# A change to a kernel

A Trainium2 kernel in raw Bass. Each change is traced through the code before it is run; then its result is given, and at the end why.

## The inputs

From the reference program:

~~~python
kernel_name = 'mk_gnn_ffn_d4_gnn_r32_7aec33'
~~~

The reference program's inputs, by name, type and shape:

~~~text
x: float32 [3125, 256]
src: int32 [53125]
dst: int32 [53125]
edge_attr_3: float32 [53125, 3]
edge_weight: float32 [53125]
L0_gnn_W_neigh: float32 [256, 256]
L0_gnn_W_self: float32 [256, 256]
L0_gnn_b_self: float32 [256]
L0_ffn_attention_mask: float32 [8, 1, 1, 128]
L0_ffn_wr: float32 [256, 1]
L0_ffn_br: float32 [1]
L0_ffn_w1: float32 [256, 1024]
L0_ffn_b1: float32 [1024]
L0_ffn_w2: float32 [1024, 256]
L0_ffn_b2: float32 [256]
L1_gnn_W: float32 [256, 256]
L1_gnn_a_src: float32 [8, 32]
L1_gnn_a_dst: float32 [8, 32]
L1_gnn_edge_W: float32 [256, 3]
L1_gnn_edge_b: float32 [256]
L1_gnn_bias: float32 [256]
L1_ffn_gate_w: float32 [256, 8]
L1_ffn_gate_b: float32 [8]
L1_ffn_w1: float32 [8, 256, 1024]
L1_ffn_b1: float32 [8, 1024]
L1_ffn_w2: float32 [8, 1024, 256]
L1_ffn_b2: float32 [8, 256]
L2_gnn_weight_l: float32 [256, 256]
L2_gnn_bias_l: float32 [256]
L2_gnn_weight_r: float32 [256, 256]
L2_gnn_bias_r: float32 [256]
L2_ffn_gamma: float32 [256]
L2_ffn_beta: float32 [256]
L2_ffn_Wr: float32 [256, 8]
L2_ffn_br: float32 [8]
L2_ffn_W1: float32 [8, 256, 512]
L2_ffn_b1: float32 [8, 512]
L2_ffn_W2: float32 [8, 512, 256]
L2_ffn_b2: float32 [8, 256]
L3_gnn_W1: float32 [256, 128]
L3_gnn_b1: float32 [128]
L3_gnn_W2: float32 [128, 256]
L3_gnn_b2: float32 [256]
L3_ffn_W1: float32 [256, 1024]
L3_ffn_b1: float32 [1024]
L3_ffn_Wg: float32 [1024, 8]
L3_ffn_bg: float32 [8]
L3_ffn_Wd: float32 [8, 1024, 256]
L3_ffn_bd: float32 [8, 256]
~~~

## The kernel

This version passes the check below. Parts that the changes do not touch are left out, as marked.

~~~python
import concourse.bass as bass
from concourse import mybir
from concourse.bass import ds
from contextlib import ExitStack
F32, I32, U32 = mybir.dt.float32, mybir.dt.int32, mybir.dt.uint32
ALU, ACT, AX = mybir.AluOpType, mybir.ActivationFunctionType, mybir.AxisListType
P = 128
NODES, D = 3125, 256
EDGES = 53125
NT = 26
ROWS = NT * P
FULL = NODES // P
REST = NODES - FULL * P
ET = 416
# ... lines 15 to 19 left out
LN_FIRST = 12
LANES = 4
BF16 = mybir.dt.bfloat16
ST = 25
# ... lines 24 to 31 left out
def tensors(nc, g, stack):
    def sb(name, shape, dt=F32):
        return stack.enter_context(nc.sbuf_tensor(g.tag + name, shape, dt))
    g.x = sb("x_nodes", [P, NT, D])
    g.xn = sb("xn_nodes", [P, NT, D])
# ... lines 37 to 48 left out
    g.eps = sb("eps", [P, 1])
    g.stats = sb("ln_stats", [P, NT, 6])
    g.mv = sb("ln_mean_var", [P, NT, 2])
    g.rstd = sb("ln_rstd", [P, NT])
# ... lines 53 to 57 left out
    g.weights = nc.dram_tensor("edge_weights", (CELLS * SRC, 1), F32).ap()
    g.weights_in = [nc.alloc_semaphore(f"weights_in{k}") for k in range(LANES)]
    g.ps = [stack.enter_context(nc.psum_tensor(f"bank{b}", [P, 512], F32)) for b in range(8)]
# ... lines 61 to 67 stand in the diff
        df = stack.enter_context(nc.sbuf_tensor(g.tag + "dst_f", [P, ET], F32))
        first = stack.enter_context(nc.sbuf_tensor(g.tag + "pair_first", [1, ET // 2, 2], F32))
        of_pair = lambda v: v.rearrange("o (p k) -> o p k", k=2)[:, :, 0:1]
        block = stack.enter_context(nc.Block(g.tag + "load_graph"))
        @block.sync
        def _(sp):
# ... lines 74 to 82 stand in the diff
            nc.gpsimd.iota(g.iota[:, :], [[1, 2 * P]], base=0, channel_multiplier=0,
                           allow_small_or_imprecise_dtypes=True).then_inc(consts, 1)
# ... lines 85 to 108 left out
        def _(pe):
            pe.wait_ge(win, 2)
            pe.wait_ge(consts, 7)
            nc.tensor.matmul(g.ps[0][:, 0:ET], g.ones[0:1, :], first[0:1, :, :].rearrange("o p k -> o (p k)"), start=True, stop=True).then_inc(win_sum, 1)
def landed(eng, lanes, t):
    eng.wait_ge(lanes[t % LANES], 16 * (t // LANES + 1))
def place_counts(nc, g, pool, lo, hi):
    for t in range(lo, hi):
        if t >= LANES:
            landed(pool, g.counts_in, t - LANES)
        nc.gpsimd.indirect_dma_start(g.counts, bass.IndirectOffsetOnAxis(ap=g.cell[:, t:t + 1].bitcast(U32), axis=0),
                                     g.repeats[:, t:t + 1], None).then_inc(g.counts_in[t % LANES], 16)
def place_weights(nc, g, pool, lo, hi):
    for t in range(lo, hi):
        if t >= LANES:
            landed(pool, g.weights_in, t - LANES)
        nc.gpsimd.indirect_dma_start(g.weights, bass.IndirectOffsetOnAxis(ap=g.share_cell[:, t:t + 1].bitcast(U32), axis=0),
                                     g.shares[:, t:t + 1], None).then_inc(g.weights_in[t % LANES], 16)
def place_weights_beside(nc, g, pool, lo, hi, signal, first, steps):
# ... lines 128 to 134 stand in the diff
        shift = stack.enter_context(nc.sbuf_tensor(g.tag + "ln_shift", [P, NT], F32))
        block = stack.enter_context(nc.Block(g.tag + "layer_norm"))
        halves, BY_ACT = ((0, LN_FIRST), (LN_FIRST, NT)), LN_FIRST + 4
        @block.vector
# ... lines 139 to 144 stand in the diff
                    nc.vector.bn_aggr(g.mv[:, t, :], g.stats[:, t, :]).then_inc(aggr, 1)
            def invert(h):
                lo, hi = halves[h]
                dve.wait_ge(root, h + 1)
# ... lines 149 to 160 left out
        def _(act):
# ... lines 162 to 172 left out
            act.wait_ge(shifted, 2)
            normalize(LN_FIRST, BY_ACT)
        @block.sync
# ... lines 176 to 187 stand in the diff
        nc.scalar.activation(idx[:, h * H:(h + 1) * H], g.srcc[:, ds(U * i + h * H, H)], ACT.Copy).then_inc(copied, 1)
def copy_next_indices(nc, g, act, i, h, idx, copied, used):
    act.wait_ge(used, U * i + (h + 2) * H)
    nc.scalar.activation(idx[:, (1 - h) * H:(2 - h) * H], g.srcc[:, ds(U * i + (h + 1) * H, H)], ACT.Copy).then_inc(copied, 1)
# ... lines 192 to 200 left out
def turn_sums(nc, g, name, chunks, den_t=None, den=None):
    with ExitStack() as stack:
        turned, back = nc.alloc_semaphore(g.tag + name + "_turned"), [nc.alloc_semaphore(g.tag + name + f"_back{k}") for k in range(2)]
        block = stack.enter_context(nc.Block(g.tag + name + "_turn_sums"))
# ... lines 205 to 216 left out
        def _(dve):
            for t in range(0, NT, 2):
                dve.wait_ge(turned, t + 1)
                last = nc.vector.tensor_copy(acc[:, t * W:(t + 1) * W], g.ps[t % 4][:, 0:W])
                if den is not None:
                    last = nc.vector.tensor_copy(den[:, t, :], g.ps[t % 4][:, W:W + HEADS])
                last.then_inc(back[0], 1)
            dve.wait_ge(back[0], NT // 2)
# ... lines 225 to 233 left out
def project(nc, g, name, weights, bias, width, stage, finish, chunks=2, meanwhile=None):
    K = len(weights)
    with ExitStack() as stack:
        sem = lambda n: nc.alloc_semaphore(g.tag + name + n)
        staged = [sem(f"_staged{k}") for k in range(K)]
        turned, lhs_ready, product, used = sem("_turned"), sem("_lhs_ready"), sem("_product"), sem("_used")
        rows = stack.enter_context(nc.sbuf_tensor(g.tag + name + "_rows", [P, 2, K, chunks * P], F32))
        lhs = stack.enter_context(nc.sbuf_tensor(g.tag + name + "_lhs", [P, 2, K * chunks * P], F32))
        block = stack.enter_context(nc.Block(g.tag + name))
# ... lines 243 to 248 left out
        def _(sp):
            if meanwhile is not None:
                meanwhile(sp)
        @block.gpsimd
        def _(pool):
            if any(who == "pool" for who, f in stage):
                with nc.gpsimd.Fori(0, NT // 2) as i:
                    for s in range(2):
                        staging(pool, "pool", 2 * i + s, s)
# ... lines 258 to 315 left out
def load_weights(nc, g, name, pairs):
    with ExitStack() as stack:
        loaded = nc.alloc_semaphore(g.tag + name + "_loaded")
        block = stack.enter_context(nc.Block(g.tag + name + "_load"))
        @block.sync
        def _(sp):
            for dst, src in pairs:
                sp.dma_start(dst, src).then_inc(loaded, 16)
            sp.wait_ge(loaded, 16 * len(pairs))
def loads(nc, g, name, pairs):
    loaded = nc.alloc_semaphore(g.tag + name + "_loaded")
    def run(sp):
        for dst, src in pairs:
            sp.dma_start(dst, src).then_inc(loaded, 16)
        sp.wait_ge(loaded, 16 * len(pairs))
    return run
def rows_in(w, c=P):
# ... lines 333 to 344 stand in the diff
NG0 = ET // G0
KEYS = 1
def layer0_sums(nc, g, a, table, w_self, b_self, inv):
    key_bytes = nc.dram_tensor("key_bytes", (3, ET * P), BF16).ap()
    with ExitStack() as stack:
        sem = lambda n: nc.alloc_semaphore(g.tag + "sum_" + n)
# ... lines 351 to 353 left out
        zeroed, weights_in, shared = sem("weights_zeroed"), sem("weights_in"), sem("shared")
        cleared, negated, far, hot, summed, added, rows_in_, row_key, stored, step, numbered, last_seen, lined, spread, ones_cast = (sem(n) for n in (
            "cleared", "negated", "far", "hot", "tile_summed", "tile_added", "rows_in", "row_key", "stored", "step", "numbered", "last_seen", "lined", "spread", "ones_cast"))
        matched, counted, turned, lifted, product, used, done = (sem(n) for n in (
            "matched", "counted", "turned", "lifted", "product", "used", "done"))
        zeros = sb("zeros", [P, SRC // 2])
# ... lines 360 to 370 left out
        block = stack.enter_context(nc.Block(g.tag + "sum_edges"))
# ... lines 372 to 400 left out
        def _(pool):
            nc.gpsimd.iota(own[:, :], [[1, ET]], base=NODES, channel_multiplier=0, allow_small_or_imprecise_dtypes=True).then_inc(numbered, 1)
            for t in range(ET):
                if t >= U:
                    pool.wait_ge(summed, (t - U) // 2 + 1)
                nc.gpsimd.indirect_dma_start(rows[:, t % U, :], None, table,
                                             bass.IndirectOffsetOnAxis(ap=g.srcc[:, t:t + 1].bitcast(U32), axis=0)).then_inc(gathered[t % U], 16)
# ... lines 408 to 597 left out
        product, added = nc.alloc_semaphore(g.tag + "nb_product"), nc.alloc_semaphore(g.tag + "nb_added")
        block = stack.enter_context(nc.Block(g.tag + "neighbours"))
        @block.tensor
        def _(pe):
            for t in range(NT):
                if t >= 8:
                    pe.wait_ge(added, t - 7)
                for c in range(2):
                    last = nc.tensor.matmul(g.ps[t % 8][:, 0:D], g.acct[:, c, t * P:(t + 1) * P], w_neigh[:, c, :], start=(c == 0), stop=(c == 1))
                last.then_inc(product, 1)
        @block.vector
        def _(dve):
            for t in range(NT):
                dve.wait_ge(product, t + 1)
                nc.vector.scalar_tensor_tensor(out=g.x[:, t, :], in0=g.ps[t % 8][:, 0:D], scalar=inv[:, t:t + 1], in1=g.x[:, t, :],
                                               op0=ALU.mult, op1=ALU.add).then_inc(added, 1)
            dve.wait_ge(added, NT)
class NormTurn:
    def __init__(self, nc, g, name, stack, xnt):
        self.nc, self.g, self.xnt = nc, g, xnt
        self.stat, self.aggr, self.root, self.inv, self.shifted, self.by_act, self.by_dve, self.turned, self.placed = (nc.alloc_semaphore(g.tag + name + n) for n in (
            "_stat", "_aggr", "_root", "_inv", "_shifted", "_by_act", "_by_dve", "_turned", "_placed"))
        self.shift = stack.enter_context(nc.sbuf_tensor(g.tag + name + "_shift", [P, NT], F32))
        self.halves = ((0, LN_FIRST), (LN_FIRST, NT))
        self.bank = lambda t: g.ps[6 + t % 2][:, 0:D]
    def normed(self, eng, t):
        if t < LN_FIRST:
            eng.wait_ge(self.by_act, t + 1)
        else:
            eng.wait_ge(self.by_dve, t - LN_FIRST + 1)
# ... lines 628 to 649 left out
    def vector(self, dve):
# ... lines 651 to 668 left out
        dve.wait_ge(self.inv, 2)
        for t in range(LN_FIRST, NT):
            nc.vector.tensor_scalar(g.xn[:, t, :], g.x[:, t, :], g.mv[:, t, 0:1], g.rstd[:, t:t + 1],
                                    ALU.subtract, ALU.mult).then_inc(self.by_dve, 1)
# ... lines 673 to 680 stand in the diff
def layer0_ffn(nc, g, a, table):
    scratch = nc.dram_tensor("score_scratch", (ROWS,), F32).ap()
    with ExitStack() as stack:
        sb = lambda n, s: stack.enter_context(nc.sbuf_tensor(g.tag + n, s, F32))
        wr, br = sb("wr_rows", [P, D]), sb("br", [P, 1])
        w1, b1, w2, b2 = sb("l0_w1", [P, 2, H0]), sb("l0_b1", [P, H0 // P]), sb("l0_w2", [P, H0 // P, D]), sb("l0_b2", [P, D])
        scores, gate, srow, xnt = sb("scores", [P, NT]), sb("gate", [P, NT]), sb("score_row", [P, ROWS]), g.acct
        weights = [(wr[:, :], across(a.l0f_wr)), (br[:, :], across(a.l0f_br)), (w1[:, :, :], rows_in(a.l0f_w1)),
                   (b1[:, :], a.l0f_b1_cols), (w2[:, :, :], rows_in(a.l0f_w2)), (b2[:, :], a.l0f_b2.to_broadcast([P, D]))]
        G = 2 * P
        NF = H0 // P
# ... lines 692 to 697 left out
            before = s2.enter_context(nc.sbuf_tensor(g.tag + "before", [P, P], F32))
# ... lines 699 to 701 left out
            loaded, front = sem("loaded"), NormTurn(nc, g, "mod_front", s2, xnt)
# ... lines 703 to 713 left out
            def _(sp):
                for dst, src in weights:
                    sp.dma_start(dst, src).then_inc(loaded, 16)
                sp.wait_ge(copied, 1)
                sp.dma_start(scratch.rearrange("(t p) -> t p", p=P), score_rows[:, :]).then_inc(stored, 16)
                sp.wait_ge(stored, 16)
                sp.dma_start(srow[:, :], across(scratch)).then_inc(across_in, 16)
# ... lines 721 to 837 left out
        alpha, bias = sb("alpha", [P, ET, HEADS]), sb("bias", [P, D])
        dst = g.acc[:, :, :].rearrange("p t d -> p (t d)")[:, 0:CE + 2].bitcast(I32)
# ... lines 840 to 854 left out
            stat, aggr, root, inv, shifted, by_dve, by_act = (sem(n) for n in ("stat", "aggr", "root", "inv", "shifted", "normed_dve", "normed_act"))
# ... lines 856 to 1024 left out
        sem = lambda n: nc.alloc_semaphore(g.tag + "s_" + n)
# ... lines 1026 to 1032 left out
        dst, onehot_t = sb("dst_across", [P, PARTS, Q * P], I32), sb("onehot_t", [P, 4, 2, P])
# ... lines 1034 to 1037 left out
        block = stack.enter_context(nc.Block(g.tag + "edge_scores"))
        hflat = hs[:, :, :].rearrange("p t d -> p (t d)")
        @block.gpsimd
        def _(pool):
            for t in range(ET):
                if t >= U and t % Q == 0:
                    pool.wait_ge(put[t // Q % PARTS], 16 * (t // U))
                nc.gpsimd.indirect_dma_start(rows[:, t % U, :], None, htable,
                                             bass.IndirectOffsetOnAxis(ap=g.srcc[:, t:t + 1].bitcast(U32), axis=0)).then_inc(gathered[t % U], 16)
# ... lines 1047 to 1092 left out
        def _(act):
            for t in range(ET):
                act.wait_ge(encoded, t + 1)
                if t >= 4:
                    act.wait_ge(mixed, t - 3)
                nc.scalar.activation(enc[:, t % 4, :], g.ps[t % 4][:, 0:D], ACT.Relu).then_inc(relued, 1)
# ... lines 1099 to 1154 left out
        sem = lambda n: nc.alloc_semaphore(g.tag + "m_" + n)
# ... lines 1156 to 1162 left out
        dist, same, before = sb("dist", [P, P], I32), sb("same_head", [P, P], I32), sb("chunk_mask", [P, 2, P])
        cand, cand2, carry, same_f, dist_f = sb("cand", [P, 2, P]), sb("cand2", [P, 2, P]), sb("carry", [P, 2]), sb("same_f", [P, P]), sb("dist_f", [P, P])
        goes_on = sb("goes_on", [P, 2, P])
        block = stack.enter_context(nc.Block(g.tag + "edge_softmax"))
# ... lines 1167 to 1170 left out
        def _(pool):
            nc.gpsimd.iota(dist[:, :], [[-1, P]], base=0, channel_multiplier=1).then_inc(diff, 1)
            place_weights(nc, g, pool, PLACED[2], PLACED[3])
# ... lines 1174 to 1221 left out
            def done(ins):
                count[0] += 1
                ins.then_inc(step, 1)
                dve.wait_ge(step, count[0])
# ... lines 1226 to 1287 left out
def weighted_sum(nc, g, kept, weight, bias):
    with ExitStack() as stack:
        sem = lambda n: nc.alloc_semaphore(g.tag + "w_" + n)
        sb = lambda n, s, d=F32: stack.enter_context(nc.sbuf_tensor(g.tag + "w_" + n, s, d))
        loaded = [sem(f"loaded{k}") for k in range(RG)]
        weighed, summed, added, cleared, negated, far, hot, blank, zeroed, biased, turned, raised = (sem(n) for n in (
            "weighed", "summed", "added", "cleared", "negated", "far", "hot", "blank", "counts_zeroed", "biased", "turned", "raised"))
        rows, part = sb("rows", [P, RG, Q, D]), sb("part", [P, 4, 2, D])
        onehot, dist, minus_local = sb("onehot", [P, 4, 3 * P]), sb("dist", [P, 2, 3 * P]), sb("minus_local", [P, ET])
        PAIRS = ET // 2
        sums = lambda p: g.ps[p % 4][:, :].rearrange("p (c n) -> p c n", c=2)
        no_edges = sb("no_edges", [P, CELLS], BF16)
        block = stack.enter_context(nc.Block(g.tag + "weighted_sum"))
# ... lines 1301 to 1313 left out
        def _(pool):
# ... lines 1315 to 1321 stand in the diff
                pe.wait_ge(hot, p + 1)
                if p >= 4:
                    pe.wait_ge(added, p - 3)
                pe.wait_ge(weighed, p + 1)
# ... lines 1326 to 1388 left out
E = 8
class Route:
    pass
def route(nc, g, name, logits, picks, capacity, slots, r, src, table, place=None):
    with ExitStack() as stack:
        sem = lambda n: nc.alloc_semaphore(g.tag + name + n)
        sb = lambda n, s, d=F32: stack.enter_context(nc.sbuf_tensor(g.tag + name + n, s, d))
        step, masks, counted, shifted, expd, table_stored, sorted_hot, scaled_hot, inverted = (sem(n) for n in (
            "_step", "_masks", "_counted", "_shifted", "_exp", "_table_stored", "_sorted_hot", "_scaled_hot", "_inverted"))
        T, S = r.tiles, 5 if r.weighs else 2
        room = g.acct[:, :, :].rearrange("p c n -> p (c n)").bitcast(BF16)
        piece = lambda k, lo, w: room[:, (k * (P + S * T) + lo) * NT:(k * (P + S * T) + lo + w) * NT].rearrange("p (t n) -> p t n", t=NT)
# ... lines 1401 to 1410 left out
        zeros, ni, nf, ends = sb("_zeros", [P, NT]), sb("_ni", [P, E], I32), sb("_nf", [P, E]), sb("_ends", [P, E])
        start, rowf, flag, start_row, tile_no, owner = sb("_start", [P, E]), sb("_rowf", [P, NT]), sb("_flag", [P, NT]), sb("_start_row", [P, NT]), sb("_tile_no", [1, 64]), sb("_owner", [1, 64])
        expt, z = sb("_expt", wide), sb("_z", [P, NT])
        block = stack.enter_context(nc.Block(g.tag + name))
# ... lines 1415 to 1417 left out
        def _(sp):
            sp.dma_start(table.rearrange("(t p) d -> p t d", p=P), src[:, :, :]).then_inc(table_stored, 16)
            sp.wait_ge(table_stored, 16)
# ... lines 1421 to 1457 left out
            def done(ins):
                count[0] += 1
                ins.then_inc(step, 1)
                dve.wait_ge(step, count[0])
# ... lines 1462 to 1562 left out
def new_route(nc, g, stack, name, picks, rows, weighs=False):
# ... lines 1564 to 1567 left out
    r.take, r.put, r.slot_weight = sb("_take", [P, rows // P], I32), sb("_put", [P, rows // P], I32), sb("_slot_weight", [P, rows // P])
    r.back = nc.dram_tensor(g.tag + name + "_back", (picks * ROWS + rows, D), F32).ap()
    return r
def clear_tiles(r, zeros):
    by_tile = r.back[0:ROWS, :].rearrange("(t p) d -> p t d", p=P)
    return [(by_tile[:, lo:min(lo + 8, NT), :], zeros.rearrange("p (t d) -> p t d", d=D)[:, 0:min(8, NT - lo), :]) for lo in range(0, NT, 8)]
def clear_pads(r, picks, zeros):
    return [(r.back[k * ROWS + lo:k * ROWS + hi, :], zeros[0:hi - lo, :]) for k in range(picks) for lo, hi in ((NODES, (FULL + 1) * P), ((FULL + 1) * P, ROWS))]
def take_rows(nc, r, table, rows, t):
# ... lines 1577 to 1594 stand in the diff
            for c, (lo, hi) in enumerate(chunks):
                dve.wait_ge(back_in[c], 16 * picks)
# ... lines 1597 to 1608 left out
def norm_gate(nc, g, name, wg, pairs, bias, logits, out, zeros, clears, gamma=None, beta=None, g_cols=None, b_cols=None, start=None, place=None):
# ... lines 1610 to 1612 left out
        sem = lambda n: nc.alloc_semaphore(g.tag + name + n)
        loaded, zero, cleared = sem("_loaded"), sem("_zero"), sem("_cleared")
        stat, aggr, root, inv, shifted, normed, scaled, widened = (sem(n) for n in (
            "_stat", "_aggr", "_root", "_inv", "_shifted", "_normed", "_scaled", "_widened"))
        turned, placed, product, lined, back, folded, summed, finished = (sem(n) for n in (
            "_turned", "_placed", "_product", "_lined", "_back", "_folded", "_summed", "_finished"))
        sb = lambda n, sh: stack.enter_context(nc.sbuf_tensor(g.tag + name + n, sh, F32))
        shift, line, small = sb("_shift", [P, NT]), sb("_line", [E, 2, 512]), sb("_small", [P, 2 * E])
# ... lines 1621 to 1779 left out
CAP, SLOTS, H1 = -(-5 * NODES // (4 * E)), 512, 1024
FILLED = CAP + CAP % 2
def layer1_ffn(nc, g, a, table):
    with ExitStack() as stack:
        sb = lambda n, s, d=F32: stack.enter_context(nc.sbuf_tensor(g.tag + n, s, d))
        wg, bg, logits = sb("gate_w", [P, 2, E]), sb("gate_b", [1, E]), sb("logits", [P, NT, E])
        r = new_route(nc, g, stack, "sw", 1, E * SLOTS, weighs=True)
# ... lines 1787 to 1794 stand in the diff
            sb2 = lambda n, s: s2.enter_context(nc.sbuf_tensor(g.tag + "e_" + n, s, F32))
            loaded = [sem(f"loaded{s}") for s in range(2)]
            stored = [sem(f"stored{s}") for s in range(2)]
# ... lines 1798 to 1804 stand in the diff
            block = s2.enter_context(nc.Block(g.tag + "experts"))
# ... lines 1806 to 1880 left out
            def _(dve):
# ... lines 1882 to 1887 left out
                def done(ins):
                    step[0] += 1
                    ins.then_inc(masked, 1)
                    dve.wait_ge(masked, step[0])
                for e in range(E):
                    s = e % 2
# ... lines 1894 to 1912 stand in the diff
                    for n in range(NR):
# ... lines 1914 to 1927 stand in the diff
        collect_rows(nc, g, "sw", r, 1, [g.acc])
H2 = 512
T2 = (2 * NODES + E * (P - 1)) // P
T2 += T2 % 2
def layer2_ffn(nc, g, a, table):
    with ExitStack() as stack:
# ... lines 1934 to 1942 left out
        with ExitStack() as s2:
            sb2 = lambda n, s: s2.enter_context(nc.sbuf_tensor(g.tag + n, s, F32))
            gamma, beta, wr, br, logits = sb2("gamma", [P, D]), sb2("beta", [P, D]), sb2("wr", [P, 2, E]), sb2("br", [1, E]), sb2("logits", [P, NT, E])
            g_cols, b_cols = sb2("gamma_cols", [P, 2]), sb2("beta_cols", [P, 2])
            ready = nc.alloc_semaphore(g.tag + "mo_weights_loaded")
            held = weights + [(b1, across(a.l2f_b1)), (b2, across(a.l2f_b2))]
            def load_experts(sp):
                for dst, src in held:
                    sp.dma_start(dst, src).then_inc(ready, 16)
# ... lines 1952 to 1958 stand in the diff
            IN, OUT = 8, 4
            loaded = [sem(f"loaded{s}") for s in range(IN)]
            stored = [sem(f"stored{s}") for s in range(OUT)]
            turned, xt_ready, hidden, biased, active, turned_h, ht_ready, product, copied = (sem(n) for n in (
# ... lines 1963 to 1967 left out
            def _(pool):
                for t in range(IN):
                    take_rows(nc, r, table, rows[:, t, :], t).then_inc(loaded[t], 16)
                for t in range(T2):
                    pool.wait_ge(copied, t + 1)
# ... lines 1973 to 1978 stand in the diff
            @block.tensor
# ... lines 1980 to 2087 left out
def layer3_ffn(nc, g, a, table):
    NF = H3 // P
    with ExitStack() as stack:
# ... lines 2091 to 2116 left out
                def _(pool):
                    nc.gpsimd.memset(zeros[:, :], 0.0).then_inc(blank, 1)
# ... lines 2119 to 2206 left out
        with ExitStack() as s2:
# ... lines 2208 to 2289 left out
            def _(pool):
                for t in range(IN):
                    take_rows(nc, r, table, rows[:, t, :], t).then_inc(loaded[t], 16)
                for t in range(T3):
                    pool.wait_ge(copied, t + 3)
                    put_rows(nc, r, y[:, t % OUT, :], t).then_inc(stored[t % OUT], 16)
                    if t + IN < T3:
# ... lines 2297 to 2304 stand in the diff
    with ExitStack() as stack:
# ... lines 2306 to 2313 stand in the diff
        first = a.dst_row[1:1 + ET * P].rearrange("(t n) -> t n", n=P)[:, 0:2]
        rest = NODES - whole * P
# ... lines 2316 to 2334 stand in the diff
            pool.wait_ge(numbered, 1)
            nc.gpsimd.iota(idx[0:rest, 0, :], [[0, 2]], base=whole * P, channel_multiplier=1).then_inc(numbered, 1)
            pool.wait_ge(stored, 16)
            pool.wait_ge(listed, 16 * (WT - whole))
# ... lines 2339 to 2349 stand in the diff
                    rows = g.xn[:, s, c * P:(c + 1) * P] if s < whole else extra[:, s - whole, c * P:(c + 1) * P]
                    for j in range(4):
                        if h == 1 and s == 0:
                            pe.wait_ge(lifted, 4 * c + j + 1)
                        last = nc.tensor.matmul(g.ps[4 * c + j][:, 0:w], rows, weights[:, i % S, j * w:(j + 1) * w], start=(s == 0), stop=(s == WT - 1))
                        if s == WT - 1 and not (c == 1 and j == 3):
                            last.then_inc(done, 1)
# ... lines 2357 to 2362 stand in the diff
                        act.wait_ge(done, 7 * h + b + 1)
                    else:
                        act.wait_ge(used, WT * (h + 1))
                    at = h * half + b % 4 * w
# ... lines 2367 to 2372 stand in the diff
            dve.wait_ge(biased, 2)
def layer2_sums(nc, g, wl, wr):
    with ExitStack() as stack:
        turned, placed, product, added = (nc.alloc_semaphore(g.tag + "o_" + n) for n in ("turned", "placed", "product", "added"))
        xnt = stack.enter_context(nc.sbuf_tensor(g.tag + "o_xnt", [P, 4, 2, P], F32))
        block = stack.enter_context(nc.Block(g.tag + "layer2_sums"))
# ... lines 2379 to 2385 stand in the diff
                if t >= 4:
# ... lines 2387 to 2405 left out
        def _(act):
            for t in range(ST):
                act.wait_ge(turned, t + 1)
                if t >= 4:
                    act.wait_ge(product, t - 3)
                nc.scalar.activation(xnt[:, t % 4, :, :], g.ps[t % 4][:, 0:D].rearrange("p (c n) -> p c n", c=2), ACT.Copy).then_inc(placed, 1)
        @block.vector
        def _(dve):
            for t in range(ST):
                dve.wait_ge(product, t + 1)
                nc.vector.tensor_tensor(g.x[:, t, :], g.x[:, t, :], g.ps[4 + t % 4][:, 0:D], ALU.add).then_inc(added, 1)
            dve.wait_ge(added, ST)
def layer2_gnn(nc, g, a, table):
# ... lines 2419 to 2427 stand in the diff
    return nc.scalar.activation(parts[:, 0, lo:hi], values[:, lo:hi], ACT.Copy)
# ... lines 2429 to 2434 left out
class Front:
    def __init__(self, nc, g, a, stack, k):
# ... lines 2437 to 2585 left out
    def __init__(self, nc, g, stack, k):
        sem = lambda n: nc.alloc_semaphore(g.tag + "mid_" + n)
        self.nc, self.g, self.k = nc, g, k
        self.turned, self.added, self.scaled, self.shifted, self.relued, self.high, self.rested, self.middle, self.low = (sem(n) for n in (
            "turned", "added", "scaled", "shifted", "relued", "high", "rested", "middle", "low"))
        self.rest = k.out[:, 0:8 * C3].rearrange("p (s d) -> p s d", s=2)
        self.span = lambda b: (4 * b * C3, min(4 * b + 4, ST) * C3)
        self.owners_ready, self.owners_count = None, 0
# ... lines 2594 to 2721 left out
        def _(pool):
            lead.gpsimd(pool)
# ... lines 2724 to 2736 left out
def layer3_gnn(nc, g, a, table):
    with ExitStack() as stack:
# ... lines 2739 to 2749 left out
        with ExitStack() as s2:
            product, placed = nc.alloc_semaphore(g.tag + "end_product"), nc.alloc_semaphore(g.tag + "end_placed")
            block = s2.enter_context(nc.Block(g.tag + "gcn_end"))
            @block.tensor
            def _(pe):
                for t in range(ST):
                    if t >= 8:
                        pe.wait_ge(placed, t - 7)
                    nc.tensor.matmul(g.ps[t % 8][:, 0:D], out[:, t * P:(t + 1) * P], w2[:, :], start=True, stop=True).then_inc(product, 1)
            @block.vector
            def _(dve):
                for t in range(ST):
                    dve.wait_ge(product, t + 1)
# ... lines 2763 to 2777 stand in the diff
    with ExitStack() as stack:
# ... lines 2779 to 2791 stand in the diff
    v = {k: _np.asarray(x) for k, x in inputs.items()}
    pad = _np.full(ET * P - EDGES, 3199, _np.int32)
# ... lines 2794 to 2835 left out
~~~

## The check

Each version is built for the chip and then run in the instruction-level simulator with its race detector on. The run must end, and the outputs must be finite and agree with the reference within bounds. A version can fail by a data race, a semaphore race, a deadlock, NaN or inf, wrong values, a read of memory that it has not written, or a refusal by the build. The simulator fills memory that was never written with NaN and refuses most reads of bytes that still belong to an earlier tile.

## Change 1, to the kernel above

~~~diff
--- before.py
+++ after.py
@@ -61,7 +61,9 @@
 def load_graph(nc, g, a):
     with ExitStack() as stack:
         sem = lambda n: nc.alloc_semaphore(g.tag + n)
-        x_cleared, x_loaded, idx_loaded = sem("x_cleared"), sem("x_loaded"), sem("idx_loaded")
+        x_cleared, idx_loaded = sem("x_cleared"), sem("idx_loaded")
+        g.x_cuts = (0, 6, LN_FIRST, FULL)
+        g.x_in = [sem(f"x_in{k}") for k in range(3)]
         consts, ident0, win = sem("consts"), sem("ident_cleared"), sem("win_ready")
         win_sum, step = sem("win_sum"), sem("window_step")
         wi = stack.enter_context(nc.sbuf_tensor(g.tag + "window_tile", [1, ET], I32))
@@ -74,9 +76,9 @@
             sp.dma_start(g.dstc[:, :], a.dst_cols).then_inc(idx_loaded, 16)
             sp.dma_start(g.srcc[:, 0:ET], a.src_cols).then_inc(idx_loaded, 16)
             sp.wait_ge(x_cleared, 1)
-            sp.dma_start(g.x[:, 0:FULL, :], a.x[0:FULL * P, :].rearrange("(t p) d -> p t d", p=P)).then_inc(x_loaded, 16)
-            sp.dma_start(g.x[0:REST, FULL, :], a.x[FULL * P:NODES, :]).then_inc(x_loaded, 16)
-            sp.wait_ge(x_loaded, 32)
+            for lo, hi, piece in zip(g.x_cuts, g.x_cuts[1:], g.x_in):
+                sp.dma_start(g.x[:, lo:hi, :], a.x[lo * P:hi * P, :].rearrange("(t p) d -> p t d", p=P)).then_inc(piece, 16)
+            sp.dma_start(g.x[0:REST, FULL, :], a.x[FULL * P:NODES, :]).then_inc(g.x_in[-1], 16)
         @block.gpsimd
         def _(pool):
             nc.gpsimd.memset(g.ident[:, :], 0.0).then_inc(ident0, 1)
@@ -128,7 +130,7 @@
     for t in range(lo, hi):
         pool.wait_ge(signal, first + (t - lo) * steps // (hi - lo))
         place_weights(nc, g, pool, t, t + 1)
-def layer_norm(nc, g, table, meanwhile=None):
+def layer_norm(nc, g, table, meanwhile=None, arrived=None):
     with ExitStack() as stack:
         sem = lambda n: nc.alloc_semaphore(g.tag + n)
         stat, aggr, root, inv, shifted, normed, scaled, stored = (sem("ln_" + n) for n in ("stat", "aggr", "root", "inv", "shifted", "normed", "scaled", "stored"))
@@ -139,6 +141,8 @@
         def _(dve):
             def statistics(lo, hi):
                 for t in range(lo, hi):
+                    if arrived is not None:
+                        arrived(dve, t)
                     nc.vector.bn_stats(g.stats[:, t, :], g.x[:, t, :]).then_inc(stat, 1)
                 dve.wait_ge(stat, hi)
                 for t in range(lo, hi):
@@ -176,12 +180,14 @@
         def _(sp):
             if meanwhile is not None:
                 meanwhile(sp)
-            sp.wait_ge(normed, NT - BY_ACT)
-            sp.wait_ge(scaled, BY_ACT)
-            if table is None:
-                return
-            sp.dma_start(table.rearrange("(t p) d -> p t d", p=P), g.xn[:, :, :]).then_inc(stored, 16)
-            sp.wait_ge(stored, 16)
+            by_tile = table.rearrange("(t p) d -> p t d", p=P)
+            pieces = ((0, 6), (6, LN_FIRST), (LN_FIRST, 21), (21, NT))
+            for lo, hi in pieces:
+                sp.wait_ge(scaled, min(hi, BY_ACT))
+                if hi > BY_ACT:
+                    sp.wait_ge(normed, hi - BY_ACT)
+                sp.dma_start(by_tile[:, lo:hi, :], g.xn[:, lo:hi, :]).then_inc(stored, 16)
+            sp.wait_ge(stored, 16 * len(pieces))
 def copy_indices(nc, g, act, i, idx, copied, used):
     for h in range(2):
         act.wait_ge(used, U * i + (h + 1) * H)
@@ -333,12 +339,18 @@
     return w.rearrange("(c p) n -> p c n", p=c)
 def across(v):
     return v.rearrange("(o n) -> o n", o=1).to_broadcast([P, v.shape[0]])
+def x_arrived(g):
+    def wait(dve, t):
+        for lo, hi, piece in zip(g.x_cuts, g.x_cuts[1:], g.x_in):
+            if t == lo:
+                dve.wait_ge(piece, 32 if hi == FULL else 16)
+    return wait
 def layer0_gnn(nc, g, a, table):
     with ExitStack() as stack:
         sb = lambda n, s: stack.enter_context(nc.sbuf_tensor(g.tag + n, s, F32))
         w_self, w_neigh, b_self, inv = sb("w_self", [P, 2, D]), sb("w_neigh", [P, 2, D]), sb("b_self", [1, D]), sb("inv_deg", [P, NT])
         layer_norm(nc, g, table, loads(nc, g, "l0g", [(w_self[:, :, :], rows_in(a.l0g_w_self_t)), (w_neigh[:, :, :], rows_in(a.l0g_w_neigh_t)),
-                                                      (b_self[:, :], a.l0g_b_self)]))
+                                                      (b_self[:, :], a.l0g_b_self)]), x_arrived(g))
         layer0_sums(nc, g, a, table, w_self, b_self, inv)
         layer0_neighbours(nc, g, w_neigh, inv)
 G0 = 8
@@ -673,8 +685,8 @@
     def place(self, dve, t):
         dve.wait_ge(self.turned, t + 1)
         self.nc.vector.tensor_copy(self.xnt[:, :, t * P:(t + 1) * P], self.bank(t).rearrange("p (c n) -> p c n", c=2)).then_inc(self.placed, 1)
-PLACED = (20, 130, 160, 250)
-COUNTED = (20, 40, 130, 360, 390)
+PLACED = (20, 150, 186, 222, 370, 386, 402)
+COUNTED = (105, 337, 371, 381)
 KEEP = max(1, int(0.5 * NODES)) - 1
 H0 = 1024
 NEG = -3.0e38
@@ -1315,7 +1327,7 @@
             nc.gpsimd.memset(no_edges[:, :], 0.0).then_inc(blank, 1)
             for t in range(ST):
                 nc.gpsimd.tensor_tensor(g.x[:, t, :], g.x[:, t, :], bias[:, :], ALU.add).then_inc(biased, 1)
-            place_weights_beside(nc, g, pool, PLACED[3], ET, summed, 1, PAIRS)
+            place_weights_beside(nc, g, pool, PLACED[3], PLACED[4], summed, 1, PAIRS)
         @block.tensor
         def _(pe):
             for p in range(PAIRS):
@@ -1577,18 +1589,27 @@
     return nc.gpsimd.indirect_dma_start(rows, None, table, bass.IndirectOffsetOnAxis(ap=r.take[:, t:t + 1].bitcast(U32), axis=0))
 def put_rows(nc, r, y, t):
     return nc.gpsimd.indirect_dma_start(r.back, bass.IndirectOffsetOnAxis(ap=r.put[:, t:t + 1].bitcast(U32), axis=0), y, None)
-def collect_rows(nc, g, name, r, picks, held):
+def collect_rows(nc, g, name, r, picks, held, out=None):
     G = 4
     with ExitStack() as stack:
         sem = lambda n: nc.alloc_semaphore(g.tag + name + n)
         chunks = [(lo, min(lo + G, NT)) for lo in range(0, NT, G)]
-        back_in, added = [sem(f"_back_in{c}") for c in range(len(chunks))], sem("_added")
+        back_in, added, out_stored = [sem(f"_back_in{c}") for c in range(len(chunks))], sem("_added"), sem("_out_stored")
         block = stack.enter_context(nc.Block(g.tag + name + "_collect"))
         @block.sync
         def _(sp):
             for c, (lo, hi) in enumerate(chunks):
                 for k in range(picks):
                     sp.dma_start(held[k][:, lo:hi, :], r.back[k * ROWS + lo * P:k * ROWS + hi * P, :].rearrange("(t p) d -> p t d", p=P)).then_inc(back_in[c], 16)
+            if out is None:
+                return
+            for lo, hi in chunks:
+                sp.wait_ge(added, min(hi, ST))
+                full = min(hi, FULL)
+                if full > lo:
+                    sp.dma_start(out[lo * P:full * P, :].rearrange("(t p) d -> p t d", p=P), g.x[:, lo:full, :]).then_inc(out_stored, 16)
+            sp.dma_start(out[FULL * P:NODES, :], g.x[0:REST, FULL, :]).then_inc(out_stored, 16)
+            sp.wait_ge(out_stored, 16 * (FULL // G + 1))
         @block.vector
         def _(dve):
             n = 0
@@ -1787,8 +1808,8 @@
         with ExitStack() as s2:
             zeros = s2.enter_context(nc.sbuf_tensor(g.tag + "zero_rows", [P, 8 * D], F32))
             norm_gate(nc, g, "sw_gate", wg, [(wg[:, :, :], rows_in(a.l1f_gate_w)), (bg[:, :], a.l1f_gate_b)], bg[0:1, :], logits, g.xn,
-                      zeros[:, :], clear_tiles(r, zeros[:, :]), place=lambda pool: place_counts(nc, g, pool, 0, COUNTED[0]))
-        route(nc, g, "sw_route", logits, 1, CAP, SLOTS, r, g.xn, table, lambda pool: place_counts(nc, g, pool, COUNTED[0], COUNTED[1]))
+                      zeros[:, :], clear_tiles(r, zeros[:, :]), place=lambda pool: place_weights(nc, g, pool, PLACED[4], PLACED[5]))
+        route(nc, g, "sw_route", logits, 1, CAP, SLOTS, r, g.xn, table, lambda pool: place_weights(nc, g, pool, PLACED[5], PLACED[6]))
         NF, NR = H1 // P, SLOTS // P
         with ExitStack() as s2:
             sem = lambda n: nc.alloc_semaphore(g.tag + "e_" + n)
@@ -1798,7 +1819,7 @@
             taken = [sem(f"taken{s}") for s in range(2)]
             turned, xt_ready, hidden, active, product, copied, weighed, masked, guarded, capped, unfilled = (
                 sem(n) for n in ("turned", "xt_ready", "hidden", "active", "product", "copied", "weighed", "masked", "guarded", "capped", "unfilled"))
-            mask, caps = s2.enter_context(nc.sbuf_tensor(g.tag + "e_mask", [P, NR * D], mybir.dt.uint8)), sb2("caps", [P, 3])
+            mask, caps = s2.enter_context(nc.sbuf_tensor(g.tag + "e_mask", [P, D], mybir.dt.uint8)), sb2("caps", [P, 3])
             BIGGEST = 3.4028234663852886e38
             w1, w2, b1, b2 = sb2("w1", [P, 2, 2, H1]), sb2("w2", [P, 2, NF, D]), sb2("b1", [P, 2, NF]), sb2("b2", [P, 2, D])
             rows, xt, ht, y = sb2("rows", [P, 2, NR, D]), sb2("xt", [P, 2, SLOTS]), sb2("ht", [P, NF, SLOTS]), sb2("y", [P, 2, NR, D])
@@ -1894,19 +1915,19 @@
                     if e >= 2:
                         dve.wait_ge(stored[s], 16 * NR * (e // 2))
                     for n in range(NR):
+                        v = y[:, s, n, :]
                         dve.wait_ge(product, NR * e + n + 2 * NR + 1)
-                        nc.vector.tensor_tensor(y[:, s, n, :], g.ps[6 + n % 2][:, 0:D], b2[:, s, :], ALU.add).then_inc(copied, 1)
+                        nc.vector.tensor_tensor(v, g.ps[6 + n % 2][:, 0:D], b2[:, s, :], ALU.add).then_inc(copied, 1)
                         dve.wait_ge(copied, NR * e + n + 3)
-                        nc.vector.tensor_scalar(y[:, s, n, :], y[:, s, n, :], r.slot_weight[:, e * NR + n:e * NR + n + 1], None, ALU.mult).then_inc(weighed, 1)
-                    dve.wait_ge(weighed, NR * (e + 1))
-                    v = y[:, s, :, :].rearrange("p n d -> p (n d)")
-                    cap = lambda k: caps[:, k:k + 1].to_broadcast([P, NR * D])
-                    for k, (op, limit) in enumerate(((ALU.is_gt, BIGGEST), (ALU.is_lt, -BIGGEST))):
-                        done(nc.vector.tensor_scalar(mask[:, :], v, limit, None, op))
-                        done(nc.vector.copy_predicated(v, mask[:, :], cap(k)))
-                    done(nc.vector.tensor_tensor(mask[:, :], v, v, ALU.not_equal))
-                    nc.vector.copy_predicated(v, mask[:, :], cap(2)).then_inc(guarded, 1)
-                    dve.wait_ge(guarded, e + 1)
+                        nc.vector.tensor_scalar(v, v, r.slot_weight[:, e * NR + n:e * NR + n + 1], None, ALU.mult).then_inc(weighed, 1)
+                        dve.wait_ge(weighed, NR * e + n + 1)
+                        cap = lambda k: caps[:, k:k + 1].to_broadcast([P, D])
+                        for k, (op, limit) in enumerate(((ALU.is_gt, BIGGEST), (ALU.is_lt, -BIGGEST))):
+                            done(nc.vector.tensor_scalar(mask[:, :], v, limit, None, op))
+                            done(nc.vector.copy_predicated(v, mask[:, :], cap(k)))
+                        done(nc.vector.tensor_tensor(mask[:, :], v, v, ALU.not_equal))
+                        nc.vector.copy_predicated(v, mask[:, :], cap(2)).then_inc(guarded, 1)
+                        dve.wait_ge(guarded, NR * e + n + 1)
             @block.gpsimd
             def _(pool):
                 def take(e):
@@ -1914,14 +1935,16 @@
                         take_rows(nc, r, table, rows[:, e % 2, n, :], e * NR + n).then_inc(taken[e % 2], 16)
                 take(0)
                 take(1)
-                first_of = lambda e: COUNTED[1] + (COUNTED[2] - COUNTED[1]) * e // E
+                first_of = lambda e: COUNTED[0] * e // E
+                left_of = lambda e: PLACED[6] + (ET - PLACED[6]) * min(e, 2) // 2
                 for e in range(E):
                     if e + 2 < E:
                         pool.wait_ge(turned, 2 * (e + 1))
                         take(e + 2)
+                    place_weights(nc, g, pool, left_of(e), left_of(e + 1))
                     place_counts(nc, g, pool, first_of(e), first_of(e + 1))
-                    pool.wait_ge(guarded, e + 1)
                     for n in range(NR):
+                        pool.wait_ge(guarded, NR * e + n + 1)
                         put_rows(nc, r, y[:, e % 2, n, :], e * NR + n).then_inc(stored[e % 2], 16)
                 for s in range(2):
                     pool.wait_ge(stored[s], 16 * NR * (E // 2))
@@ -1952,7 +1975,7 @@
             norm_gate(nc, g, "mo_gate", wr, [(wr[:, :, :], rows_in(a.l2f_wr)), (br[:, :], a.l2f_br), (g_cols[:, :], a.l2f_gamma_cols), (b_cols[:, :], a.l2f_beta_cols),
                                              (gamma[:, :], across(a.l2f_gamma)), (beta[:, :], across(a.l2f_beta))], br[0:1, :], logits, g.acc,
                       flat[:, E * (H2 + D):E * (H2 + D) + D], clear_pads(r, 2, flat[:, E * (H2 + D):E * (H2 + D) + D]), gamma, beta, g_cols, b_cols, load_experts,
-                      lambda pool: place_counts(nc, g, pool, COUNTED[4], ET))
+                      lambda pool: place_counts(nc, g, pool, COUNTED[2], COUNTED[3]))
             route(nc, g, "mo_route", logits, 2, None, None, r, g.acc, table)
         with ExitStack() as s2:
             sem = lambda n: nc.alloc_semaphore(g.tag + "e_" + n)
@@ -1973,6 +1996,8 @@
                     put_rows(nc, r, y[:, t % OUT, :], t).then_inc(stored[t % OUT], 16)
                     if t + IN < T2:
                         take_rows(nc, r, table, rows[:, t % IN, :], t + IN).then_inc(loaded[t % IN], 16)
+                    if COUNTED[3] <= COUNTED[3] + t - 4 < ET:
+                        place_counts(nc, g, pool, COUNTED[3] + t - 4, COUNTED[3] + t - 3)
                 for s in range(OUT):
                     pool.wait_ge(stored[s], 16 * ((T2 - 1 - s) // OUT + 1))
             PAIRS = T2 // 2
@@ -2297,8 +2322,44 @@
                         take_rows(nc, r, table, rows[:, t % IN, :], t + IN).then_inc(loaded[t % IN], 16)
                 for s in range(OUT):
                     pool.wait_ge(stored[s], 16 * (T3 // OUT))
-        collect_rows(nc, g, "top", r, 1, [g.xn])
-def weighted_products(nc, g, a, table, bias):
+        collect_rows(nc, g, "top", r, 1, [g.xn], g.out)
+class StepNorm:
+    def __init__(self, nc, g, name, stack, cuts):
+        self.nc, self.g, self.cuts = nc, g, cuts
+        self.stat, self.aggr, self.root, self.inv, self.shifted, self.by_act, self.by_dve = (nc.alloc_semaphore(g.tag + name + n) for n in (
+            "_stat", "_aggr", "_root", "_inv", "_shifted", "_by_act", "_by_dve"))
+        self.shift = stack.enter_context(nc.sbuf_tensor(g.tag + name + "_shift", [P, NT], F32))
+        self.BY_ACT = cuts[-2] + 4
+    def normed(self, eng, t):
+        if t < self.BY_ACT:
+            eng.wait_ge(self.by_act, t + 1)
+        else:
+            eng.wait_ge(self.by_dve, t - self.BY_ACT + 1)
+    def scalar(self, act):
+        nc, g = self.nc, self.g
+        for h, (lo, hi) in enumerate(zip(self.cuts, self.cuts[1:])):
+            act.wait_ge(self.aggr, hi)
+            nc.scalar.activation(g.rstd[:, lo:hi], g.mv[:, lo:hi, 1], ACT.Sqrt, bias=g.eps[:, 0:1]).then_inc(self.root, 1)
+            act.wait_ge(self.shifted, h + 1)
+            for t in range(lo, min(hi, self.BY_ACT)):
+                nc.scalar.activation(g.xn[:, t, :], g.x[:, t, :], ACT.Identity, bias=self.shift[:, t:t + 1], scale=g.rstd[:, t:t + 1]).then_inc(self.by_act, 1)
+    def vector(self, dve):
+        nc, g = self.nc, self.g
+        for h, (lo, hi) in enumerate(zip(self.cuts, self.cuts[1:])):
+            for t in range(lo, hi):
+                nc.vector.bn_stats(g.stats[:, t, :], g.x[:, t, :]).then_inc(self.stat, 1)
+            dve.wait_ge(self.stat, hi)
+            for t in range(lo, hi):
+                nc.vector.bn_aggr(g.mv[:, t, :], g.stats[:, t, :]).then_inc(self.aggr, 1)
+            dve.wait_ge(self.root, h + 1)
+            nc.vector.reciprocal(g.rstd[:, lo:hi], g.rstd[:, lo:hi]).then_inc(self.inv, 1)
+            dve.wait_ge(self.inv, h + 1)
+            nc.vector.scalar_tensor_tensor(out=self.shift[:, lo:hi], in0=g.mv[:, lo:hi, 0], scalar=-1.0, in1=g.rstd[:, lo:hi],
+                                           op0=ALU.mult, op1=ALU.mult).then_inc(self.shifted, 1)
+        for t in range(self.BY_ACT, NT):
+            nc.vector.tensor_scalar(g.xn[:, t, :], g.x[:, t, :], g.mv[:, t, 0:1], g.rstd[:, t:t + 1],
+                                    ALU.subtract, ALU.mult).then_inc(self.by_dve, 1)
+def weighted_products(nc, g, a, table, bias, pairs):
     S, w = 6, -(-NODES // 8)
     half = 4 * w
     whole = NODES // P
@@ -2306,8 +2367,9 @@
         sem = lambda n: nc.alloc_semaphore(g.tag + "b_" + n)
         sb = lambda n, s, d=F32: stack.enter_context(nc.sbuf_tensor(g.tag + "b_" + n, s, d))
         loaded = [sem(f"loaded{k}") for k in range(S)]
-        stored, listed, fetched, used, done, lifted, numbered, biased = (sem(n) for n in (
-            "rows_stored", "listed", "fetched", "used", "done", "lifted", "numbered", "biased"))
+        stored, listed, fetched, used, done, lifted, numbered, biased, held = (sem(n) for n in (
+            "rows_stored", "listed", "fetched", "used", "done", "lifted", "numbered", "biased", "held"))
+        norm = StepNorm(nc, g, "l2_norm", stack, (0, 4, LN_FIRST, NT))
         weights, extra, idx = sb("weights", [P, S, half]), sb("extra", [P, WT - whole, D]), sb("idx", [P, WT - whole, 2], I32)
         block = stack.enter_context(nc.Block(g.tag + "weighted_products"))
         by_row = g.weights.rearrange("(r n) o -> r (n o)", n=SRC)
@@ -2316,19 +2378,28 @@
         order = [(h, s) for h in range(2) for s in range(WT)]
         @block.sync
         def _(sp):
-            sp.dma_start(table.rearrange("(t p) d -> p t d", p=P), g.xn[:, :, :]).then_inc(stored, 16)
+            def load(i):
+                h, s = order[i]
+                sp.dma_start(weights[:, i % S, :], by_row[s * P:(s + 1) * P, h * half:(h + 1) * half]).then_inc(loaded[i % S], 16)
+            for lane in g.weights_in:
+                sp.wait_ge(lane, 16 * (ET // LANES))
+            for i in range(S):
+                load(i)
+            for dst, src in pairs:
+                sp.dma_start(dst, src).then_inc(held, 16)
             sp.wait_ge(numbered, 2)
             sp.dma_start(idx[rest:P, 0, :], first[0:P - rest, :]).then_inc(listed, 16)
             for k in range(1, WT - whole):
                 lo = P - rest + (k - 1) * P
                 n = min(P, ET - lo)
                 sp.dma_start(idx[0:n, k, :], first[lo:lo + n, :]).then_inc(listed, 16)
-            for lane in g.weights_in:
-                sp.wait_ge(lane, 16 * (ET // LANES))
-            for i, (h, s) in enumerate(order):
-                if i >= S:
-                    sp.wait_ge(used, i - S + 1)
-                sp.dma_start(weights[:, i % S, :], by_row[s * P:(s + 1) * P, h * half:(h + 1) * half]).then_inc(loaded[i % S], 16)
+            norm.normed(sp, norm.BY_ACT - 1)
+            norm.normed(sp, NT - 1)
+            sp.dma_start(table.rearrange("(t p) d -> p t d", p=P), g.xn[:, :, :]).then_inc(stored, 16)
+            for i in range(S, len(order)):
+                sp.wait_ge(used, i - S + 1)
+                load(i)
+            sp.wait_ge(held, 16 * len(pairs))
         @block.gpsimd
         def _(pool):
             nc.gpsimd.memset(idx[:, :, :], 0).then_inc(numbered, 1)
@@ -2339,11 +2410,13 @@
             for k in range(WT - whole):
                 nc.gpsimd.indirect_dma_start(extra[:, k, :], None, table,
                                              bass.IndirectOffsetOnAxis(ap=idx[:, k, 0:1].bitcast(U32), axis=0)).then_inc(fetched, 16)
-            place_counts(nc, g, pool, COUNTED[2], COUNTED[3])
+            place_counts(nc, g, pool, COUNTED[0], COUNTED[1])
         @block.tensor
         def _(pe):
             for i, (h, s) in enumerate(order):
                 pe.wait_ge(loaded[i % S], 16 * (i // S + 1))
+                if h == 0 and s < whole:
+                    norm.normed(pe, s)
                 if i == whole:
                     pe.wait_ge(fetched, 16 * (WT - whole))
                 for c in range(2):
@@ -2357,6 +2430,7 @@
                 last.then_inc(used, 1)
         @block.scalar
         def _(act):
+            norm.scalar(act)
             for h in range(2):
                 for b in range(8):
                     if b < 7:
@@ -2367,6 +2441,8 @@
                     nc.scalar.activation(g.acct[:, b // 4, at:at + w], g.ps[b][:, 0:w], ACT.Copy).then_inc(lifted, 1)
         @block.vector
         def _(dve):
+            norm.vector(dve)
+            dve.wait_ge(held, 16 * len(pairs))
             nc.vector.tensor_tensor(bias[:, 0, :], bias[:, 0, :], bias[:, 1, :], ALU.add).then_inc(biased, 1)
             dve.wait_ge(biased, 1)
             nc.vector.tensor_tensor(g.x[:, 0:ST, :], g.x[:, 0:ST, :], bias[:, 0, :].unsqueeze(1).to_broadcast([P, ST, D]), ALU.add).then_inc(biased, 1)
@@ -2379,7 +2455,7 @@
         AHEAD = 3
         @block.gpsimd
         def _(pool):
-            place_counts(nc, g, pool, COUNTED[3], COUNTED[4])
+            place_counts(nc, g, pool, COUNTED[1], COUNTED[2])
         @block.tensor
         def _(pe):
             def turn(t):
@@ -2419,9 +2495,9 @@
     with ExitStack() as stack:
         sb = lambda n, s: stack.enter_context(nc.sbuf_tensor(g.tag + n, s, F32))
         wl, wr, bias = sb("wl", [P, 2, D]), sb("wr", [P, 2, D]), sb("bias", [P, 2, D])
-        layer_norm(nc, g, None, loads(nc, g, "l2g", [(wl[:, :, :], rows_in(a.l2g_w_l)), (wr[:, :, :], rows_in(a.l2g_w_r)),
-                                    (bias[:, 0, :], a.l2g_b_l.to_broadcast([P, D])), (bias[:, 1, :], a.l2g_b_r.to_broadcast([P, D]))]))
-        weighted_products(nc, g, a, table, bias)
+        pairs = [(wl[:, :, :], rows_in(a.l2g_w_l)), (wr[:, :, :], rows_in(a.l2g_w_r)),
+                 (bias[:, 0, :], a.l2g_b_l.to_broadcast([P, D])), (bias[:, 1, :], a.l2g_b_r.to_broadcast([P, D]))]
+        weighted_products(nc, g, a, table, bias, pairs)
         layer2_sums(nc, g, wl, wr)
 C3 = 128
 def cut_high(nc, parts, values, lo, hi):
@@ -2763,15 +2839,6 @@
                     nc.vector.scalar_tensor_tensor(out=g.x[:, t, :], in0=g.ps[t % 8][:, 0:D], scalar=dinv[:, t:t + 1], in1=g.x[:, t, :],
                                                    op0=ALU.mult, op1=ALU.add).then_inc(placed, 1)
                 dve.wait_ge(placed, ST)
-def store_out(nc, g, src, out):
-    with ExitStack() as stack:
-        stored = nc.alloc_semaphore("out_stored")
-        block = stack.enter_context(nc.Block("store_out"))
-        @block.sync
-        def _(sp):
-            sp.dma_start(out[0:FULL * P, :].rearrange("(t p) d -> p t d", p=P), src[:, 0:FULL, :]).then_inc(stored, 16)
-            sp.dma_start(out[FULL * P:NODES, :], src[0:REST, FULL, :]).then_inc(stored, 16)
-            sp.wait_ge(stored, 32)
 def build(nc, a, out, stages):
     g = Core()
     g.tag = ""
@@ -2779,13 +2846,13 @@
         tensors(nc, g, stack)
         table = nc.dram_tensor("xn_rows", (ROWS, D), F32).ap()
         load_graph(nc, g, a)
+        g.out = out
         for s in stages:
             g.tag = s.__name__ + "_"
             held = nc.snapshot_sems()
             s(nc, g, a, table)
             nc.clear_and_free_semaphores(nc.allocated_since(held))
             nc.all_engine_barrier()
-        store_out(nc, g, g.x, out)
 def _layout(inputs):
     import numpy as _np
     n = lambda v: _np.ascontiguousarray(_np.asarray(v))
~~~

### Trace

1. The diff, in order.
- `load_graph`: `x_loaded` becomes three semaphores `g.x_in` with cuts (0, 6, 12, 24). The final wait on sync goes.
- `layer_norm`: `arrived(dve, t)` before each `bn_stats`; the table store is cut into four pieces; the `None` path goes.
- `x_arrived` is new and layer 0 passes it.
- `PLACED` and `COUNTED` get new values; the weight and count scatters move to other blocks.
- `collect_rows` gets `out` and stores `g.x` itself; `store_out` goes.
- Layer 1 experts: `mask` shrinks to [P, D], and the capping and `guarded` go per `n`.
- Layer 2 experts: one `place_counts` per trip.
- `StepNorm` is new and runs inside `weighted_products`, on `g.stats`, `g.mv`, `g.rstd`, `g.xn`, `g.x`. The sync order changes, `held` covers the four `pairs`, and `layer_norm` leaves `layer2_gnn`.

2. Does each read of `g.x` in layer 0 wait for its load? FULL = 24 and REST = 53. Pieces 0 and 1 end at 16. Piece 2 receives tiles 12..23 and the 53 rows, so it ends at 32. DVE waits at t = 0 (16), t = 6 (16) and t = 12 (32, since hi == FULL). Tiles 24 and 25 come after the t = 12 wait, and sync had passed `x_cleared` before its DMAs. Each wait needs every increment on its semaphore, which respects the Trainium skill's DMA page: only the full count means landed. ScalarE reads `g.x` after `shifted`, downstream of DVE. The semaphores predate `snapshot_sems`, so no stage clears them. Closed.

3. Store pieces, with BY_ACT = 16. (0,6) waits `scaled` 6; (6,12) waits 12; (12,21) waits `scaled` 16 and `normed` 5; (21,26) waits 16 and 10. The final wait is 64 for four DMAs. The old waits asked for 16 and 10 as well, so the totals match. Closed.

4. Do the scatters cover every column? Weights: softmax 186..222, weighted sum 222..370, gate 370..386, route 386..402, then experts `left_of` = 402, 409, 416, 416 and so on. The beside loop's largest wait is 1 + 147*208//148 = 207, within 208 pairs. Counts: experts 0..105, products 105..337, sums 337..371, gate 371..381. Layer 2 experts have T2 = 7266//128 = 56; the condition holds for t = 4..38, which gives 381..415. Each lane gets 104 scatters, and `16 * (ET // LANES)` is 1664. Each scatter waits for the previous one of its lane. The earlier weight scatters and the final reader of the counts are in left-out lines.

5. Layer 1 experts, NR = 4. At e = 0, n = 0: `weighed` 1, five masked steps, `guarded` 1. At e = 3, n = 2: `weighed` 15, `guarded` 15. At e = 7, n = 3 both are 32. The pool waits for the same `NR * e + n + 1` before that `put_rows`. In the next trip of `n`, `mask` is rewritten only after DVE has waited for `guarded`. `v` is [P, 256], as are `mask` and `cap(k)`. Reuse of `y` at e = 2 still waits for `stored[0]` 64, made by the four puts of e = 0. Closed.

6. `collect_rows` with `out`: the chunks are (0,4)..(24,26). The first six store full tiles, the last has full = 24 = lo and stores none, then the 53 rows follow. That is seven DMAs, and `FULL // G + 1` = 7. Sync's largest wait on `added` is min(26, 25) = 25. How DVE increments `added` is left out.

7. `weighted_products`, deadlock? Sync waits for the weight lanes, issues loads 0..5 and the pairs, then waits `numbered` 2 from the pool. It then waits `by_act` 16 (`BY_ACT = cuts[-2] + 4` = 16) and `by_dve` 10. PE can run i = 0..5 from the first loads. Load 6 waits `used` 1, which PE gives. At i = 24 PE waits for `fetched`, whose chain is `stored`, issued before load 6. No cycle appears.

8. `StepNorm` counts. The cuts give (0,4), (4,12), (12,26). `stat` and `aggr` reach 4, 12, 26. ACT makes `root` 1, 2, 3; DVE makes `inv` and `shifted` 1, 2, 3. ACT normalizes 0..3, 4..11, 12..15, ending at `by_act` 16; DVE normalizes 16..25, ending at `by_dve` 10. PE at s = 15 waits `by_act` 16, and at s = 23 waits `by_dve` 8. ACT's read of `rstd` follows `shifted`, and DVE waited for `inv` before it. DVE's read of `mv` follows `root`, which followed `aggr`. Closed for those bytes.

9. Who still reads `g.x` when it is written? After `norm.vector(dve)` DVE runs `dve.wait_ge(held, 16 * len(pairs))`, the add into `bias` with `biased` 1, and then writes `g.x[:, 0:ST, :]`, tiles 0..24. ACT's reads are `nc.scalar.activation(g.xn[:, t, :], g.x[:, t, :], ACT.Identity, ...)` for t = 0..15. Before this change `layer_norm` was a block of its own ahead of this write; now both stand in one block.

10. Tiles 0..11: ACT issues their reads before the third Sqrt, and DVE waits `root` 3. ScalarE is a strict FIFO according to the Trainium skill, so these may be taken as covered. Tiles 12..15: ACT starts them only after `act.wait_ge(self.shifted, 3)`. DVE raises that third `shifted` and then issues ten `tensor_scalar` for tiles 16..25, with no wait. Nothing on DVE waits for `by_act`.

11. Could another wait order them indirectly? `held` is raised only by the four pair DMAs, which sync issues before `norm.normed(sp, norm.BY_ACT - 1)`, so it says nothing of ACT's last reads. `biased` 1 is DVE's own. The waiters on `by_act` are sync and PE, and neither signals DVE before this write. The last link from ACT to DVE is `root` 3, earlier than the reads of tiles 12..15. ACT's four reads and DVE's write to `g.x[:, 12:16, :]` are therefore unordered. The Trainium skill's overview calls the engines independent unless a semaphore stands between them. The ten DVE instructions between may delay the write, but a delay is no ordering.

12. The remaining part: `bias` is loaded before `held` 64, and the pool in this block touches `idx`, `extra` and counts only. The `table` store reads `g.xn`, which the bias add does not touch. No second fault appears.

13. The one fault found is the write-after-read on `g.x` tiles 12..15 between ScalarE's normalization and VectorE's bias add. It lacks an ordering edge on every schedule. Values would probably still be right, as the reads likely finish first, so the race detector should be the first to object. The doubt lies in left-out lines and in how strictly the detector treats a pair that timing keeps apart. The forecast is a data race in `weighted_products`.

Verdict before the run: it fails with a data race (chance of passing: 12 in 100).

### Result

The version failed with a data race.

~~~text
RaceCondition: Single-core race (core 0)
WRITE(x_nodes) without proper synchronization with prior op READ(x_nodes) which is Activation instruction #2054, but this WRITE is only synchronized with Activation instructions through #2053.
Prior Instruction I-40161 : ACT Activation wait:S[layer2_gnn_l2_norm_shifted]>=3 out=[dt.float32@xn_nodes_set+3072:[[6656, 128], [1, 256]]] in=[dt.float32@x_nodes_set+3072:[[6656, 128], [1, 256]], dt.float32@layer2_gnn_l2_norm_shift_set+12:[[26, 128], [1, 1]], dt.float32@ln_rstd_set+12:[[26, 128], [1, 1]], 0] func=ActivationFunctionType.Identity  update:S[layer2_gnn_l2_norm_by_act]++1
Current Instruction I-40279 : DVE TensorTensor wait:S[layer2_gnn_b_biased]>=1 out=[dt.float32@x_nodes_set:[[6656, 128], [1, 6400]]] in=[dt.float32@x_nodes_set:[[6656, 128], [1, 6400]], dt.float32@layer2_gnn_bias_set:[[512, 128], [0, 25], [1, 256]]] op=AluOpType.add  update:S[layer2_gnn_b_biased]++1
~~~

## Trying a fix

Steps 10 and 11 found it: the ACT read #2054, gated by `shifted` 3 at offset 3072 = 12 * 256, is tile 12; VectorE's 6400-column write is ordered only through #2053. A repair must make VectorE wait for `by_act` 16, which counts tile 15.

~~~diff
--- before.py
+++ after.py
@@ -2443,4 +2443,5 @@
         def _(dve):
             norm.vector(dve)
+            norm.normed(dve, norm.BY_ACT - 1)
             dve.wait_ge(held, 16 * len(pairs))
             nc.vector.tensor_tensor(bias[:, 0, :], bias[:, 0, :], bias[:, 1, :], ALU.add).then_inc(biased, 1)
~~~

`normed` with t = 15 makes VectorE wait for `by_act` 16, raised by the last ScalarE read of `g.x`. ScalarE needs only `shifted` 3 for it, which VectorE raised earlier, so no cycle arises. No memory or semaphore is added. The remaining risk is a later fault hidden so far, in the moved count scatters or in `collect_rows` with `out`, whose left-out lines cannot be checked; it weighs little against the plain cure. Chance of passing: 84 in 100.

The patched version passed the check.

The pass confirms that the added wait cures the race, and that no later fault the check finds was hidden by it; the patched version was not run on a chip. The wait orders slightly more than needed: the `held` wait and the sum into `bias`, which touch no `g.x`, now follow ScalarE's last read. Placed after `dve.wait_ge(biased, 1)`, it would leave them free to overlap. The try's "must" is too strict: any order that puts the write after ScalarE's read of tile 15 would do, and `by_act` 16 is one such wait.

## Why change 1 failed

The deciding rule is the one that step 11 cites: engines run independently unless a semaphore orders them, and unsynchronized access to one memory is a real hazard. A chip could therefore normalize tiles 12..15 with the bias already added; the ten `tensor_scalar` and the sum into `bias` in between may hide this by timing (not run).

The trace in hindsight. The forecast of the trace was right, and by the real cause. Steps 9 to 11 decided it. Step 10 set the tiles at risk as 12..15. Step 11 miscounts the DVE instructions between: with the sum into `bias` they are eleven, not ten. Step 12's list for the pool is too short: its DMAs also read `table`, `g.cell` and `g.repeats`, none of which is `g.x`. The result settles step 13's doubt whether the detector objects to a pair that timing may keep apart. Steps 4 and 6 rested partly on left-out lines, namely the earlier weight scatters, the reader of the counts and how `added` grows; the patched version's pass supports them in the simulator.

To carry over. When a normalization is merged into the block that later overwrites its input, check that the overwrite is ordered, directly or through other engines, after the last read made by each other engine, not merely after an earlier signal such as the square root's.
